# A change to a kernel

A Trainium2 kernel in raw Bass for eight cores. Each change is traced through the code before it is run; then its result is given, and at the end why.

## The inputs

From the reference program:

~~~python
kernel_name = 'mk_seq_postln_d1_jaxref_1024_51e3da'
def setup_inputs(seed: int = 0):
    np.random.seed(seed)
    _w = jnp.asarray
    def _L0_attn_setup():
        import jax, jax.numpy as jnp
        import numpy as np
        from jax import lax
        BATCH, LENGTH, D_MODEL = (2, 2048, 1024)
        D_STATE, D_CONV, D_INNER = (16, 4, 2048)
        key = jax.random.key(seed)
        ks = jax.random.split(key, 9)
        s = 0.02
        return {'x': jax.random.normal(ks[0], (BATCH, LENGTH, D_MODEL), jnp.float32), 'W_in': jax.random.normal(ks[1], (D_MODEL, 2 * D_INNER), jnp.float32) * s, 'conv_w': jax.random.normal(ks[2], (D_INNER, 1, D_CONV), jnp.float32) * s, 'conv_b': jax.random.normal(ks[3], (D_INNER,), jnp.float32) * s, 'W_xproj': jax.random.normal(ks[4], (D_INNER, 2 * D_STATE), jnp.float32) * s, 'W_dt': jax.random.normal(ks[5], (D_INNER, D_INNER), jnp.float32) * s, 'b_dt': jax.random.normal(ks[6], (D_INNER,), jnp.float32) * s, 'A_log': jnp.log(jnp.arange(1, D_STATE + 1, dtype=jnp.float32)), 'D_param': jnp.ones((D_INNER,), jnp.float32), 'W_out': jax.random.normal(ks[7], (D_INNER, D_MODEL), jnp.float32) * s}
    _L0_attn_in = _L0_attn_setup()
    def _L0_ffn_setup():
        import jax, jax.numpy as jnp
        import numpy as np
        TOP_K = 2
        key = jax.random.key(seed)
        ks = jax.random.split(key, 8)
        B, S, D = (2, 2048, 1024)
        N_r, N_s = (16, 2)
        u = jax.random.normal(ks[0], (B, S, D), dtype=jnp.float32)
        centroids = jax.random.normal(ks[1], (N_r, D), dtype=jnp.float32)
        expert_biases = jnp.zeros((N_r,), dtype=jnp.float32)
        Wr = jax.random.normal(ks[2], (N_r, D, D), dtype=jnp.float32) * (1.0 / np.sqrt(D))
        br = jax.random.normal(ks[3], (N_r, D), dtype=jnp.float32) * 0.01
        Ws = jax.random.normal(ks[4], (N_s, D, D), dtype=jnp.float32) * (1.0 / np.sqrt(D))
        bs = jax.random.normal(ks[5], (N_s, D), dtype=jnp.float32) * 0.01
        return {'u': u, 'centroids': centroids, 'expert_biases': expert_biases, 'Wr': Wr, 'br': br, 'Ws': Ws, 'bs': bs}
    _L0_ffn_in = _L0_ffn_setup()
    _d = {
        "L0_attn_x": _L0_attn_in["x"],
        "L0_attn_W_in": _L0_attn_in["W_in"],
        "L0_attn_conv_w": _L0_attn_in["conv_w"],
        "L0_attn_conv_b": _L0_attn_in["conv_b"],
        "L0_attn_W_xproj": _L0_attn_in["W_xproj"],
        "L0_attn_W_dt": _L0_attn_in["W_dt"],
        "L0_attn_b_dt": _L0_attn_in["b_dt"],
        "L0_attn_A_log": _L0_attn_in["A_log"],
        "L0_attn_D_param": _L0_attn_in["D_param"],
        "L0_attn_W_out": _L0_attn_in["W_out"],
        "L0_ffn_centroids": _L0_ffn_in["centroids"],
        "L0_ffn_expert_biases": _L0_ffn_in["expert_biases"],
        "L0_ffn_Wr": _L0_ffn_in["Wr"],
        "L0_ffn_br": _L0_ffn_in["br"],
        "L0_ffn_Ws": _L0_ffn_in["Ws"],
        "L0_ffn_bs": _L0_ffn_in["bs"],
    }
    _x0 = _d["L0_attn_x"]
    _d["L0_attn_x"] = jax.random.normal(jax.random.fold_in(jax.random.key(seed), 1), (4, 4096, 1024), dtype=_x0.dtype)
    del _x0
    return _d
~~~

## The kernel

This version passes the check below. Parts that the changes do not touch are left out, as marked.

~~~python
import contextlib
import numpy as np
import concourse.bass as bass
import concourse.mybir as mybir
from concourse.bass_utils import run_bass_kernel_spmd
F32 = mybir.dt.float32
BF16 = mybir.dt.bfloat16
U8 = mybir.dt.uint8
ALU = mybir.AluOpType
AF = mybir.ActivationFunctionType
AX = mybir.AxisListType
D = 1024
C2 = 2048
NST = 16
# ... lines 15 to 37 stand in the diff
_CHAINED = _Chained()
class Ctr:
    def __init__(self, es, nc, name):
        self.sem = es.enter_context(nc.semaphore(name))
# ... lines 42 to 49 left out
_CHAIN_OPS = {
# ... lines 51 to 55 left out
    "select", "copy_predicated", "reciprocal", "activation", "copy", "mul", "add", "square",
# ... lines 57 to 62 left out
    def wait_ge(self, sem, v):
        return self._e.wait_ge(sem, v)
    def dma_start(self, *a, **k):
        self._e.wait_ge(self._c.sem, self._c.n)
        inst = self._e.dma_start(*a, **k)
        inst.then_inc(self._c.sem, 16)
        self._c.n += 16
        return _CHAINED
# ... lines 71 to 85 left out
class Chain:
# ... lines 87 to 89 left out
    def wait_ge(self, sem, v):
        return self._e.wait_ge(sem, v)
    def dma_start(self, *a, **k):
        return self._e.dma_start(*a, **k)
    def __getattr__(self, name):
# ... lines 95 to 99 left out
                inst.then_inc(self._c.sem, 1)
                self._c.n += 1
                return _CHAINED
            return wrap
# ... lines 104 to 143 stand in the diff
    nc._es = es
    dm = lambda n, s, t, k="ExternalInput": nc.dram_tensor(n, s, t, kind=k).ap()
    xT = dm("xT", [D, TV], F32)
    flag = dm("flag", [128, 1], F32)
    W_inx = dm("W_inx", [16, 128, 2 * 8 * 128], F32)
    convd = dm("convd", [8, 128, 2 * 4 * 128], F32)
    W_dtx = dm("W_dtx", [8, 128, 2 * CT * 128], F32)
    W_xp = dm("W_xp", [128, CT * 32], F32)
    cols = dm("cols", [128, 3 * CT + NST], F32)
    W_out = dm("W_out", [C2, D], F32)
    centT = dm("centT", [D, NST], F32)
    eb = dm("eb", [NST], F32)
    WrT = dm("WrT", [NEXP, D, D], F32)
    br = dm("br", [NEXP, D], F32)
    WsT = dm("WsT", [2, D, D], F32)
    bs = dm("bs", [2, D], F32)
# ... lines 160 to 168 stand in the diff
    sb = lambda n, s, t: es.enter_context(nc.sbuf_tensor(n, s, t))
    sid128 = sb("sid128", [128, 128], F32)
    PP = es.enter_context(nc.psum_tensor("PP", [128, 4096], F32))
    pb = [PP[:, i * 512:(i + 1) * 512] for i in range(8)]
    esF = contextlib.ExitStack()
    sf = lambda n, s, t: esF.enter_context(nc.sbuf_tensor(n, s, t))
# ... lines 175 to 180 stand in the diff
    wcv = [sf(f"wcv{i}", [128, 2 * 4 * 128], BF16) for i in range(NCV)]
    wdt = [sf(f"wdt{i}", [128, 2 * CT * 128], BF16) for i in range(NDT)]
    xiraw = sf("xiraw", [128, CT * (TA + 3)], BF16)
# ... lines 184 to 211 stand in the diff
    s_init = S("s_init")
    s_negA = S("s_negA")
    s_expA = S("s_expA")
    s_x = [S(f"s_x{i}") for i in range(2)]
# ... lines 216 to 221 stand in the diff
    s_u = S("s_u")
    s_xib = S("s_xib")
# ... lines 224 to 247 stand in the diff
                ge.wait_ge(s_mm, USE[key] + 1)
            ge.dma_start(
# ... lines 250 to 280 stand in the diff
        sy.dma_start(out=sid128[:], in_=id128f).then_inc(s_const, 16)
# ... lines 282 to 325 stand in the diff
                te.wait_ge(s_x[k % 2], 16 * (k // 2 + 1))
                te.wait_ge(s_wx[j % NX], 16 * (j // NX + 1))
                for c in range(2):
                    for q in range(8):
                        mm = te.matmul(b[:, c * TA:(c + 1) * TA],
                                       wx[j % NX][:, (c * 8 + q) * 128:(c * 8 + q + 1) * 128],
                                       xb[k % 2][:, q * TA:(q + 1) * TA],
                                       start=(q == 0), stop=(q == 7))
                mm.then_inc(s_mm, 1)
            if kind == "cv":
                j = SLOT[key]
                te.wait_ge(s_ev, USE[("xi", k, p)] + 1)
                te.wait_ge(s_halo, k + 1)
                te.wait_ge(s_wcv[j % NCV], 16 * (j // NCV + 1))
                for c in range(2):
                    for tap in range(4):
                        mm = te.matmul(b[:, c * TA:(c + 1) * TA],
                                       wcv[j % NCV][:, (c * 4 + tap) * 128:(c * 4 + tap + 1) * 128],
                                       xr3[:, 2 * p + c, tap:tap + TA],
                                       start=(tap == 0), stop=(tap == 3))
# ... lines 346 to 367 stand in the diff
            for s in range(NSTEP):
                for key in stage_at(k, s):
                    run(key)
                if k >= 0 and is_real(k):
                    r = k * NSTEP + s - NR0
# ... lines 373 to 388 stand in the diff
            b = bank(key)
            se.wait_ge(s_mm, i + 1)
            if kind == "xi":
# ... lines 392 to 405 stand in the diff
                                        in_=b[:, c * TA:(c + 1) * TA],
                                        func=AF.Identity, bias=cvb_c[:, ct:ct + 1])
                ins.then_inc(s_ev, 1)
# ... lines 409 to 580 stand in the diff
    cS = Ctr(es, nc, "cS")
    cT = Ctr(es, nc, "cT")
    cA = Ctr(es, nc, "cA")
# ... lines 584 to 587 left out
    def emit(_):
# ... lines 589 to 596 left out
        te = nc.tensor
        ve = Chain(nc.vector, cV)
        se = Chain(nc.scalar, cA)
        ge = DmaQ(nc.gpsimd, cL)
        sy = DmaQ(nc.sync, cS)
# ... lines 602 to 629 left out
        def ph_barrier():
            for eng in (te, ve, se, ge, sy):
# ... lines 632 to 637 left out
        def emit_ln(in_b, out_b, W, sq_b, stat, mu_bc, rs_bc):
# ... lines 639 to 647 left out
            for dt_i in range(DT):
                cT.inc(te.matmul(pb[b1][0:1, 0:W], ones1[:], i3[:, dt_i, :],
# ... lines 650 to 652 left out
            for dt_i in range(DT):
                cT.inc(te.matmul(pb[b2][0:1, 0:W], ones1[:], sq3[:, dt_i, :],
# ... lines 655 to 657 left out
            cV.inc(ve.tensor_scalar_mul(stat[0:1, 0 * TC:0 * TC + W], pb[b1][0:1, 0:W], 1.0 / D))
            cV.inc(ve.tensor_scalar_mul(stat[0:1, 1 * TC:1 * TC + W], pb[b2][0:1, 0:W], 1.0 / D))
# ... lines 660 to 671 left out
            cV.inc(ve.tensor_scalar(stat[0:1, 4 * TC:4 * TC + W], stat[0:1, 4 * TC:4 * TC + W], -1.0, 3.0,
                                    ALU.mult, ALU.add))
# ... lines 674 to 677 left out
            cT.inc(te.matmul(pb[b1][:, 0:W], onesr[:], stat[0:1, 0 * TC:0 * TC + W],
                             start=True, stop=True), 1)
            cT.inc(te.matmul(pb[b2][:, 0:W], onesr[:], stat[0:1, 4 * TC:4 * TC + W],
# ... lines 681 to 683 left out
            mu3 = pb[b1][:, 0:W].rearrange("p (o t) -> p o t", o=1).broadcast_to([128, DT, W])
            rs3 = pb[b2][:, 0:W].rearrange("p (o t) -> p o t", o=1).broadcast_to([128, DT, W])
            o3 = out_b.rearrange("p (d t) -> p d t", t=W)
            cV.inc(ve.tensor_tensor(o3, i3, mu3, ALU.subtract))
            cV.inc(ve.tensor_tensor(o3, o3, rs3, ALU.mult))
# ... lines 689 to 697 left out
        neginf = sb("neginf", [128, NST], F32)
        scent = sb("scent", [128, DT * NST], BF16)
        u_b = sb("u_b", [128, CT * TA], F32)
        sres_b = sb("sres_b", [128, CT * TA], F32)
        d_b = sb("d_b", [128, CT * TA], F32)
        du_b = sb("du_b", [128, CT * TA], F32)
        cS.inc(sy.dma_start(out=bsum_c[:],
                            in_=bs[0].rearrange("(c p) -> p c", p=128),
                            allow_slow_non_contiguous=True), 16)
        cS.inc(sy.dma_start(out=bs_t[:],
                            in_=bs[1].rearrange("(c p) -> p c", p=128),
                            allow_slow_non_contiguous=True), 16)
        cS.inc(sy.dma_start(out=eb_col[:], in_=eb.rearrange("(n o) -> n o", o=1)), 16)
        cS.inc(sy.dma_start(out=sid16[:], in_=id16f), 16)
        cL.inc(ge.dma_start(out=scent[:].rearrange("p (k c) -> p k c", c=NST),
# ... lines 713 to 739 left out
        cL.inc(ge.dma_start(out=wout[:].rearrange("p (k c) -> p k c", c=D),
                            in_=W_out.rearrange("(k p) c -> p k c", p=128)), 16)
# ... lines 742 to 766 left out
        for cc in range(NCC):
# ... lines 768 to 790 left out
            sy.wait_ge(cV.sem, u2_V)
# ... lines 792 to 852 left out
        cA.inc(se.activation(out=gates_rb[:], in_=gates_r[:], func=AF.Copy))
        sy.wait_ge(cA.sem, cA.n)
        cS.inc(sy.dma_start(out=gates_hbm, in_=gates_r[:]), 16)
# ... lines 856 to 867 left out
        cL.inc(ge.dma_start(out=wbr[:], in_=br), 16)
# ... lines 869 to 875 left out
        def gbc_chain(tch, grp):
            par = grp % 2
            buf = gbc2_b[par]
            if gbc_cons[par]:
                sy.wait_ge(cV.sem, gbc_cons[par])
# ... lines 881 to 884 left out
            for k in [1, 2, 4, 8, 16, 32, 64]:
                sy.wait_ge(cS.sem, cS.n)
                cS.inc(sy.dma_start(out=buf[k:2 * k, :], in_=buf[0:k, :]), 16)
            gbc_S[par] = cS.n
        for tch in range(NCC):
# ... lines 890 to 896 left out
            def load_wr(e, wi_):
                if wr_freeT[wi_]:
                    ge.wait_ge(cT.sem, wr_freeT[wi_])
# ... lines 900 to 918 left out
            for ei, e in enumerate(experts):
# ... lines 920 to 943 left out
                last = (ei == len(experts) - 1)
# ... lines 945 to 965 left out
            sy.wait_ge(cV.sem, cV.n)
# ... lines 967 to 969 left out
            sy.wait_ge(cV.sem, out_V)
# ... lines 971 to 973 left out
            sy.wait_ge(cV.sem, cV.n)
        sy.wait_ge(cS.sem, cS.n)
# ... lines 976 to 980 left out
def kernel(L0_attn_x, L0_attn_W_in, L0_attn_conv_w, L0_attn_conv_b,
# ... lines 982 to 985 left out
    B = x.shape[0]
# ... lines 987 to 989 left out
    convd = np.zeros((8, 128, 2, 4, 128), np.float32)
# ... lines 991 to 995 left out
    W_inx = cc(W_in.transpose(2, 1, 3, 0, 4)).reshape(16, 128, 2 * 8 * 128)
    W_dt = np.asarray(L0_attn_W_dt).reshape(CT, 128, 8, 2, 128)
    W_dtx = cc(W_dt.transpose(2, 1, 3, 0, 4)).reshape(8, 128, 2 * CT * 128)
    W_xp = cc(np.asarray(L0_attn_W_xproj).reshape(CT, 128, 32).transpose(1, 0, 2)).reshape(128, CT * 32)
# ... lines 1000 to 1005 left out
    common = dict(
        W_inx=W_inx, convd=convd.reshape(8, 128, 1024), W_dtx=W_dtx, W_xp=W_xp, cols=colv,
# ... lines 1008 to 1031 left out
~~~

## The check

Each version is built for the chip and then run in the instruction-level simulator with its race detector on. The run must end, and the outputs must be finite and agree with the reference within bounds. A version can fail by a data race, a semaphore race, a deadlock, NaN or inf, wrong values, a read of memory that it has not written, or a refusal by the build. The simulator fills memory that was never written with NaN and refuses most reads of bytes that still belong to an earlier tile.

## Change 1, to the kernel above

~~~diff
--- before.py
+++ after.py
@@ -15,23 +15,25 @@
 TV = 4096
 TH = 2048
 TA = 256
-TAp = TA + 1
 NK = TV // TA
 PK = TH // TA
-HC = 8
-HW = HC * TA
-HWp = HC * TAp
-NSTEP = 2 * NST
+QC = 4
+QW = QC * TA
+NSTEP = 4 * NST
+NQ = 4 * NK
+NR0 = PK * NSTEP
+NS = NK * NSTEP
 TC = 512
 NCC = TH // TC
 CT = C2 // 128
 DT = D // 128
 NEXP = 16
 EPS = 1e-5
-NBC = 6
 NX = 3
 NCV = 2
 NDT = 2
+NB = 3
+NY = 2
 class _Chained:
     def then_inc(self, *a):
         return self
@@ -104,40 +106,58 @@
         return fn
 def is_real(k):
     return k >= PK
+def dt_step(c):
+    return 32 + (29 * c) // 16
 def stage_at(k, s):
     out = []
     if k + 1 < NK:
-        if s % 2 == 1 and s < 16:
-            out.append(("xi", k + 1, s // 2))
-        if s % 2 == 0 and 2 <= s <= 16:
-            out.append(("cv", k + 1, s // 2 - 1))
-        if s == 18:
+        if s % 3 == 0 and s < 24:
+            out.append(("xi", k + 1, s // 3))
+        if s % 3 == 2 and s < 26:
+            out.append(("cv", k + 1, s // 3))
+        if s == 30:
             out.append(("bc", k + 1, 0))
-        if s % 2 == 0 and 18 <= s <= 30:
-            out.append(("dt", k + 1, (s - 18) // 2))
-        if s == 31:
-            out.append(("dt", k + 1, 7))
-    if k >= 0 and is_real(k):
-        if s in (5, 7, 9, 11):
-            out.append(("rs", k, (s - 5) // 2))
-        if s in (21, 23, 25, 27):
-            out.append(("rs", k, 4 + (s - 21) // 2))
+        for c in range(CT):
+            if s == dt_step(c):
+                out.append(("dt", k + 1, c))
+    if k >= 0 and is_real(k) and s % 3 == 1 and s < 24:
+        out.append(("rs", k, s // 3))
     return out
-def bank_use_numbers():
-    use, ring = {}, {"x": 0, "cv": 0, "dt": 0}
-    slot = {}
+def weight_of(key):
+    kind, k, p = key
+    if kind == "xi":
+        return ("x", p)
+    if kind == "rs":
+        return ("x", 8 + p)
+    if kind == "cv":
+        return ("cv", p)
+    if kind == "dt" and p % 2 == 0:
+        return ("dt", p // 2)
+    return None
+def number_stages():
+    use, slot, last, at = {}, {}, {}, {}
+    ring = {"x": 0, "cv": 0, "dt": 0}
     n = 0
     for k in range(-1, NK):
         for s in range(NSTEP):
             for key in stage_at(k, s):
                 use[key] = n
+                at[key] = (k, s)
                 n += 1
-                r = {"xi": "x", "rs": "x", "cv": "cv", "dt": "dt"}.get(key[0])
-                if r:
-                    slot[key] = ring[r]
-                    ring[r] += 1
-    return use, slot
-USE, SLOT = bank_use_numbers()
+                w = weight_of(key)
+                if w:
+                    slot[key] = ring[w[0]]
+                    ring[w[0]] += 1
+                if key[0] == "dt" and key[2] % 2 == 1:
+                    slot[key] = slot[("dt", key[1], key[2] - 1)]
+                if key in slot:
+                    r = {"xi": "x", "rs": "x"}.get(key[0], key[0])
+                    last[(r, slot[key])] = key
+    return use, slot, last, at
+USE, SLOT, LAST, AT = number_stages()
+DEPTH = {"x": NX, "cv": NCV, "dt": NDT}
+def decay_slot(st):
+    return st % 3 if st < NR0 else st % 2
 def build_nc():
     nc = bass.Bass("TRN2", target_bir_lowering=False)
     es = contextlib.ExitStack()
@@ -160,9 +180,13 @@
     id16f = dm("id16f", [16, 16], F32)
     id128f = dm("id128f", [128, 128], F32)
     spk = "Internal"
+    wbx = dm("wbx", [16, 128, 2 * 8 * 128], BF16, spk)
+    wbc = dm("wbc", [8, 128, 2 * 4 * 128], BF16, spk)
+    wbd = dm("wbd", [8, 128, 2 * CT * 128], BF16, spk)
     g_sp = dm("g_sp", [NK, 128, CT * TA], BF16, spk)
     u2_sp = dm("u2_sp", [NCC, 128, DT * TC], F32, spk)
     bc_hbm = dm("bc_hbm", [NK, 32, TA], F32, spk)
+    b0_hbm = dm("b0_hbm", [NK, NST], F32, spk)
     ffnin_sp = dm("ffnin_sp", [NCC, 128, DT * TC], F32, spk)
     gates_hbm = dm("gates_hbm", [16, TH], F32, spk)
     oT = dm("oT", [D, TH], F32, "ExternalOutput")
@@ -175,6 +199,7 @@
     flag_col = sf("flag_col", [128, 1], F32)
     colt = sf("colt", [128, 3 * CT + NST], F32)
     negA = sf("negA", [128, NST], F32)
+    zero4 = sf("zero4", [128, QC], F32)
     wxp = sf("wxp", [128, CT * 32], BF16)
     xb = [sf(f"xb{i}", [128, 8 * TA], BF16) for i in range(2)]
     wx = [sf(f"wx{i}", [128, 2 * 8 * 128], BF16) for i in range(NX)]
@@ -184,28 +209,29 @@
     xib = sf("xib", [128, CT * TA], BF16)
     u_b = [sf(f"u{i}", [128, CT * TA], F32) for i in range(2)]
     d_b = [sf(f"d{i}", [128, CT * TA], F32) for i in range(2)]
-    sres = sf("sres", [128, HW], F32)
-    du = sf("du", [128, HW], F32)
-    dA_b = [sf(f"dA{i}", [128, HWp], F32) for i in range(2)]
-    dBu = sf("dBu", [128, HWp], F32)
-    h_b = sf("h", [128, HWp], F32)
-    ym = [sf(f"ym{i}", [128, HW], F32) for i in range(2)]
-    bcl = [sf(f"bcl{i}", [128, 2 * TA], F32) for i in range(NBC)]
+    sres = sf("sres", [128, CT * TA], F32)
+    du = [sf(f"du{i}", [128, QW], F32) for i in range(2)]
+    dBu = [sf(f"dBu{i}", [128, QW], F32) for i in range(NB)]
+    h_b = [sf(f"h{i}", [128, QW], F32) for i in range(2)]
+    ym = [sf(f"ym{i}", [128, QW], F32) for i in range(NY)]
+    bcl = [sf(f"bcl{i}", [128, 2 * TA], F32) for i in range(NST)]
     bcst = [sf(f"bcst{i}", [32, TA], F32) for i in range(2)]
-    g_b = sf("g", [128, HW], BF16)
-    carry = sf("carry", [128, 2 * NST * HC], F32)
+    b0t = [sf(f"b0t{i}", [128, NST], F32) for i in range(2)]
+    g_b = [sf(f"g{i}", [128, QW], BF16) for i in range(2)]
+    carry = sf("carry", [128, NSTEP * QC], F32)
+    zt = [sf(f"zt{i}", [128, NST * QC], F32) for i in range(2)]
+    wt = sf("wt", [128, NST * QC], F32)
+    hc = [sf(f"hc{i}", [128, NST * QC], F32) for i in range(2)]
     cvb_c = colt[:, 0:CT]
     bdt_c = colt[:, CT:2 * CT]
     Dp_c = colt[:, 2 * CT:3 * CT]
     Alog = colt[:, 3 * CT:3 * CT + NST]
+    ct3 = lambda ap: ap.rearrange("p (c t) -> p c t", t=TA)
+    nc4 = lambda ap: ap.rearrange("p (n c) -> p n c", c=QC)
     xr3 = xiraw[:].rearrange("p (c n) -> p c n", n=TA + 3)
-    dA3 = [t[:].rearrange("p (c n) -> p c n", n=TAp) for t in dA_b]
-    dBu3 = dBu[:].rearrange("p (c n) -> p c n", n=TAp)
-    h3 = h_b[:].rearrange("p (c n) -> p c n", n=TAp)
-    du3 = du[:].rearrange("p (c t) -> p c t", t=TA)
-    ym3 = [t[:].rearrange("p (c t) -> p c t", t=TA) for t in ym]
-    d3 = [[d_b[i][:, hf * HW:(hf + 1) * HW].rearrange("p (c t) -> p c t", t=TA)
-           for hf in range(2)] for i in range(2)]
+    dec = [PP[:, i * QW:(i + 1) * QW] for i in range(3)]
+    YB = PP[:, 2 * QW:3 * QW]
+    quarter = lambda buf, qd: buf[:, qd * QW:(qd + 1) * QW]
     S = lambda n: es.enter_context(nc.semaphore(n))
     s_const = S("s_const")
     s_wxp = S("s_wxp")
@@ -216,6 +242,8 @@
     s_wx = [S(f"s_wx{i}") for i in range(NX)]
     s_wcv = [S(f"s_wcv{i}") for i in range(NCV)]
     s_wdt = [S(f"s_wdt{i}") for i in range(NDT)]
+    s_wst = {r: [S(f"s_wst_{r}{i}") for i in range(DEPTH[r])] for r in ("x", "cv", "dt")}
+    s_wres = S("s_wres")
     s_mm = S("s_mm")
     s_ev = S("s_ev")
     s_halo = S("s_halo")
@@ -224,24 +252,36 @@
     s_d = S("s_d")
     s_sr = S("s_sr")
     s_bcw = S("s_bcw")
-    s_bc = [S(f"s_bc{i}") for i in range(NBC)]
+    s_b0w = S("s_b0w")
+    s_b0 = [S(f"s_b0{i}") for i in range(2)]
+    s_bc = [S(f"s_bc{i}") for i in range(NST)]
     s_dA = S("s_dA")
     s_pad = S("s_pad")
     s_car = S("s_car")
     s_du = S("s_du")
+    s_z = S("s_z")
+    s_e = S("s_e")
+    s_pb = S("s_pb")
+    s_hc = S("s_hc")
     s_dbu = S("s_dbu")
     s_scan = S("s_scan")
     s_ym = S("s_ym")
     s_ya = S("s_ya")
     s_cb = S("s_cb")
     s_g = S("s_g")
-    s_gst = S("s_gst")
-    NR0 = PK * NSTEP
-    NS = NK * NSTEP
+    s_gst = [S(f"s_gst{i}") for i in range(2)]
+    s_w = {"x": s_wx, "cv": s_wcv, "dt": s_wdt}
+    wslot = {"x": wx, "cv": wcv, "dt": wdt}
+    wsrc = {"x": W_inx, "cv": convd, "dt": W_dtx}
+    wbf = {"x": wbx, "cv": wbc, "dt": wbd}
+    lead_stores = {r: [0] * DEPTH[r] for r in DEPTH}
+    for key in SLOT:
+        if key[1] == 0 and weight_of(key):
+            r = weight_of(key)[0]
+            lead_stores[r][SLOT[key] % DEPTH[r]] += 1
     def bank(key):
-        return pb[4 + USE[key] % 4]
+        return pb[6 + USE[key] % 2]
     def pool_front(ge):
-        ge.dma_start(out=wxp[:], in_=W_xp).then_inc(s_wxp, 16)
         def load_x(k):
             if k >= 2:
                 key = ("rs", k - 2, 7) if is_real(k - 2) else ("xi", k - 2, 7)
@@ -250,31 +290,86 @@
                 out=xb[k % 2][:].rearrange("p (q t) -> p q t", t=TA),
                 in_=xT.rearrange("(q p) t -> p q t", p=128)[:, :, k * TA:(k + 1) * TA],
             ).then_inc(s_x[k % 2], 16)
+        def cast_weights(key):
+            r, i = weight_of(key)
+            j, dep = SLOT[key], DEPTH[weight_of(key)[0]]
+            if j >= dep:
+                ge.wait_ge(s_mm, USE[LAST[(r, j - dep)]] + 1)
+                ge.wait_ge(s_wst[r][j % dep], 16 * (j // dep))
+            ge.dma_start(out=wslot[r][j % dep][:], in_=wsrc[r][i]).then_inc(s_w[r][j % dep], 16)
+        def cast_u(k):
+            if k >= 1:
+                ge.wait_ge(s_mm, USE[("dt", k - 1, CT - 1)] + 1)
+            for qd in range(4):
+                ge.wait_ge(s_u, 4 * k + qd + 1)
+                ge.tensor_copy(quarter(xib, qd), quarter(u_b[k % 2], qd)).then_inc(s_xib, 1)
+        def prepare(q):
+            k, qd = q // 4, q % 4
+            ge.wait_ge(s_d, q + 1)
+            ge.wait_ge(s_u, q + 1)
+            if q >= 2:
+                ge.wait_ge(s_dbu, NST * (q - 1))
+                ge.wait_ge(s_hc, q - 1)
+            ge.tensor_tensor(du[q % 2][:], quarter(d_b[k % 2], qd), quarter(u_b[k % 2], qd),
+                             ALU.mult).then_inc(s_du, 1)
+            d0 = ct3(quarter(d_b[k % 2], qd))[:, :, 0:1].rearrange("p c o -> p o c")
+            ge.tensor_tensor(nc4(zt[q % 2][:]), d0.broadcast_to([128, NST, QC]),
+                             negA[:].rearrange("p (n o) -> p n o", o=1).broadcast_to([128, NST, QC]),
+                             ALU.mult).then_inc(s_z, 1)
+        def carry_in(q):
+            k, qd = q // 4, q % 4
+            ge.wait_ge(s_e, q + 1)
+            if q >= 4:
+                ge.wait_ge(s_car, NST * (q - 3))
+            ge.wait_ge(s_b0[k % 2], 16 * (k // 2 + 1))
+            ge.wait_ge(s_du, q + 1)
+            if q >= 1:
+                ge.wait_ge(s_hc, q)
+            w = slice(qd * NST * QC, (qd + 1) * NST * QC)
+            ge.tensor_tensor(zt[q % 2][:], zt[q % 2][:], carry[:, w], ALU.mult).then_inc(s_pb, 1)
+            du0 = ct3(du[q % 2][:])[:, :, 0:1].rearrange("p c o -> p o c")
+            ge.tensor_tensor(nc4(wt[:]), du0.broadcast_to([128, NST, QC]),
+                             b0t[k % 2][:].rearrange("p (n o) -> p n o", o=1)
+                             .broadcast_to([128, NST, QC]), ALU.mult).then_inc(s_pb, 1)
+            ge.wait_ge(s_pb, 2 * (q + 1))
+            if q >= 2:
+                ge.wait_ge(s_pad, NST * (q - 1))
+            ge.tensor_tensor(hc[q % 2][:], zt[q % 2][:], wt[:], ALU.add).then_inc(s_hc, 1)
+        ge.dma_start(out=wxp[:], in_=W_xp).then_inc(s_wxp, 16)
         load_x(0)
-        x_use = {SLOT[q]: q for q in SLOT if q[0] in ("xi", "rs")}
-        cv_use = {SLOT[q]: q for q in SLOT if q[0] == "cv"}
-        dt_use = {SLOT[q]: q for q in SLOT if q[0] == "dt"}
-        for k in range(-1, NK):
-            for s in range(NSTEP):
-                for key in stage_at(k, s):
-                    if key[0] in ("xi", "rs"):
-                        j = SLOT[key]
-                        if j >= NX:
-                            ge.wait_ge(s_mm, USE[x_use[j - NX]] + 1)
-                        src = W_inx[key[2] + (8 if key[0] == "rs" else 0)]
-                        ge.dma_start(out=wx[j % NX][:], in_=src).then_inc(s_wx[j % NX], 16)
-                    if key[0] == "cv":
-                        j = SLOT[key]
-                        if j >= NCV:
-                            ge.wait_ge(s_mm, USE[cv_use[j - NCV]] + 1)
-                        ge.dma_start(out=wcv[j % NCV][:], in_=convd[key[2]]).then_inc(s_wcv[j % NCV], 16)
-                    if key[0] == "dt":
-                        j = SLOT[key]
-                        if j >= NDT:
-                            ge.wait_ge(s_mm, USE[dt_use[j - NDT]] + 1)
-                        ge.dma_start(out=wdt[j % NDT][:], in_=W_dtx[key[2]]).then_inc(s_wdt[j % NDT], 16)
-            if k + 2 < NK:
+        load_x(1)
+        lead = sorted((key for key in SLOT if key[1] == 0 and weight_of(key)), key=lambda q: USE[q])
+        for s in range(NSTEP):
+            for key in lead:
+                if max(0, AT[key][1] - 8) == s:
+                    cast_weights(key)
+            if s == 28:
+                cast_u(0)
+        for p in range(8):
+            ge.dma_start(out=wbx[8 + p], in_=W_inx[8 + p]).then_inc(s_wres, 16)
+        ge.wait_ge(s_negA, 1)
+        ge.wait_ge(s_init, 5)
+        prepare(0)
+        carry_in(0)
+        for st in range(NS):
+            k, s = st // NSTEP, st % NSTEP
+            q, n = st // NST, st % NST
+            if s == 28 and k + 1 < NK:
+                cast_u(k + 1)
+            if s == 40 and k + 2 < NK:
                 load_x(k + 2)
+            ge.wait_ge(s_bc[n], 16 * (k + 1))
+            ge.wait_ge(s_du, q + 1)
+            if st >= NB:
+                ge.wait_ge(s_scan, st - NB + 1)
+            ge.tensor_tensor(ct3(dBu[st % NB][:])[:, :, 1:TA], ct3(du[q % 2][:])[:, :, 1:TA],
+                             bcl[n][:, 1:TA].rearrange("p (o t) -> p o t", o=1)
+                             .broadcast_to([128, QC, TA - 1]), ALU.mult).then_inc(s_dbu, 1)
+            if q + 1 < NQ:
+                if n == 8:
+                    prepare(q + 1)
+                if n == 13:
+                    carry_in(q + 1)
     def sp_front(sy):
         sy.dma_start(out=colt[:], in_=cols).then_inc(s_const, 16)
         sy.dma_start(out=flag_col[:], in_=flag).then_inc(s_const, 16)
@@ -282,44 +377,89 @@
         def store_bc(k):
             sy.wait_ge(s_ev, USE[("bc", k, 0)] + 1)
             sy.dma_start(out=bc_hbm[k], in_=bcst[k % 2][:]).then_inc(s_bcw, 16)
+            sy.dma_start(out=b0_hbm[k].rearrange("(n o) -> n o", o=1),
+                         in_=bcst[k % 2][0:NST, 0:1]).then_inc(s_b0w, 16)
+        def load_b0(k):
+            sy.wait_ge(s_b0w, 16 * (k + 1))
+            if k >= 2:
+                sy.wait_ge(s_hc, 4 * (k - 1))
+            sy.dma_start(out=b0t[k % 2][:], in_=b0_hbm[k:k + 1, :].broadcast_to([128, NST])
+                         ).then_inc(s_b0[k % 2], 16)
+        def load_bc(k, n):
+            sy.wait_ge(s_bcw, 16 * (k + 1))
+            if k >= 1:
+                last = (k - 1) * NSTEP + 3 * NST + n
+                if last >= NR0:
+                    sy.wait_ge(s_ym, last - NR0 + 1)
+                else:
+                    sy.wait_ge(s_dbu, last + 1)
+            if is_real(k):
+                sy.dma_start(
+                    out=bcl[n][:].rearrange("p (j t) -> p j t", t=TA),
+                    in_=bc_hbm[k].rearrange("(j n) t -> n j t", n=NST)[n:n + 1]
+                    .broadcast_to([128, 2, TA])).then_inc(s_bc[n], 16)
+            else:
+                sy.dma_start(out=bcl[n][:, 0:TA],
+                             in_=bc_hbm[k][n:n + 1, :].broadcast_to([128, TA])
+                             ).then_inc(s_bc[n], 16)
         def store_g(q):
-            r = q - 2 * PK
+            r = q - 4 * PK
             sy.wait_ge(s_g, r + 1)
-            sy.dma_start(out=g_sp[q // 2][:, (q % 2) * HW:(q % 2 + 1) * HW],
-                         in_=g_b[:]).then_inc(s_gst, 16)
-        store_bc(0)
+            sy.dma_start(out=quarter(g_sp[q // 4], q % 4), in_=g_b[r % 2][:]).then_inc(s_gst[r % 2], 16)
+        def keep_weights(key):
+            r, i = weight_of(key)
+            j, dep = SLOT[key], DEPTH[weight_of(key)[0]]
+            sy.wait_ge(s_w[r][j % dep], 16 * (j // dep + 1))
+            sy.dma_start(out=wbf[r][i], in_=wslot[r][j % dep][:]).then_inc(s_wst[r][j % dep], 16)
+        def load_weights(key):
+            r, i = weight_of(key)
+            j, dep = SLOT[key], DEPTH[weight_of(key)[0]]
+            sy.wait_ge(s_mm, USE[LAST[(r, j - dep)]] + 1)
+            if key[0] == "rs":
+                sy.wait_ge(s_wres, 128)
+            sy.dma_start(out=wslot[r][j % dep][:], in_=wbf[r][i]).then_inc(s_w[r][j % dep], 16)
+        issue = {}
+        for key in sorted(SLOT, key=lambda q: USE[q]):
+            if weight_of(key) and key[1] > 0:
+                r = weight_of(key)[0]
+                pk, ps = AT[LAST[(r, SLOT[key] - DEPTH[r])]]
+                at = (0, 0) if pk < 0 else (pk, ps + 1) if ps + 1 < NSTEP else (pk + 1, 0)
+                issue.setdefault(at, []).append(key)
+        for s in range(NSTEP):
+            for key in stage_at(-1, s):
+                if weight_of(key):
+                    keep_weights(key)
+            if s == 32:
+                store_bc(0)
+                load_b0(0)
+                for n in range(NST):
+                    load_bc(0, n)
+        for r in DEPTH:
+            for i in range(DEPTH[r]):
+                sy.wait_ge(s_wst[r][i], 16 * lead_stores[r][i])
         for st in range(NS):
             k, s = st // NSTEP, st % NSTEP
-            n = s % NST
-            if s == 26 and k + 1 < NK:
-                store_bc(k + 1)
-            if s == 0:
-                sy.wait_ge(s_bcw, 16 * (k + 1))
-            if st >= NBC:
-                if st - NBC >= NR0:
-                    sy.wait_ge(s_ym, st - NBC - NR0 + 1)
-                else:
-                    sy.wait_ge(s_dbu, st - NBC + 1)
-            slot = bcl[st % NBC]
-            if is_real(k):
-                sy.dma_start(
-                    out=slot[:].rearrange("p (j t) -> p j t", t=TA),
-                    in_=bc_hbm[k].rearrange("(j n) t -> n j t", n=NST)[n:n + 1]
-                    .broadcast_to([128, 2, TA])).then_inc(s_bc[st % NBC], 16)
-            else:
-                sy.dma_start(out=slot[:, 0:TA],
-                             in_=bc_hbm[k][n:n + 1, :].broadcast_to([128, TA])
-                             ).then_inc(s_bc[st % NBC], 16)
-            e = st - 1 - NBC
-            if e >= NR0 and e % NST == NST - 1:
-                store_g(e // NST)
-        store_g(2 * NK - 1)
+            q, n = st // NST, st % NST
+            for key in issue.get((k, s), []):
+                load_weights(key)
+            if k + 1 < NK:
+                if s == 32:
+                    store_bc(k + 1)
+                if s == 34:
+                    load_b0(k + 1)
+                if s >= 49:
+                    load_bc(k + 1, s - 49)
+            if s == 0 and k >= 1:
+                load_bc(k, NST - 1)
+            if n == 2 and q - 1 >= 4 * PK:
+                store_g(q - 1)
+        store_g(NQ - 1)
     def pe_front(te):
         def run(key):
             kind, k, p = key
             i = USE[key]
-            if i >= 4:
-                te.wait_ge(s_ev, i - 3)
+            if i >= 2:
+                te.wait_ge(s_ev, i - 1)
             b = bank(key)
             if kind in ("xi", "rs"):
                 j = SLOT[key]
@@ -346,22 +486,21 @@
                 mm.then_inc(s_mm, 1)
             if kind == "bc":
                 te.wait_ge(s_wxp, 16)
-                te.wait_ge(s_xib, 2 * (k + 1))
+                te.wait_ge(s_xib, 4 * (k + 1))
                 for q in range(CT):
                     mm = te.matmul(b[0:32, 0:TA], wxp[:, q * 32:(q + 1) * 32],
                                    xib[:, q * TA:(q + 1) * TA],
                                    start=(q == 0), stop=(q == CT - 1))
                 mm.then_inc(s_mm, 1)
             if kind == "dt":
-                j = SLOT[key]
-                te.wait_ge(s_xib, 2 * (k + 1))
+                j, c = SLOT[key], p % 2
+                te.wait_ge(s_xib, 4 * (k + 1))
                 te.wait_ge(s_wdt[j % NDT], 16 * (j // NDT + 1))
-                for c in range(2):
-                    for q in range(CT):
-                        mm = te.matmul(b[:, c * TA:(c + 1) * TA],
-                                       wdt[j % NDT][:, (c * CT + q) * 128:(c * CT + q + 1) * 128],
-                                       xib[:, q * TA:(q + 1) * TA],
-                                       start=(q == 0), stop=(q == CT - 1))
+                for q in range(CT):
+                    mm = te.matmul(b[:, 0:TA],
+                                   wdt[j % NDT][:, (c * CT + q) * 128:(c * CT + q + 1) * 128],
+                                   xib[:, q * TA:(q + 1) * TA],
+                                   start=(q == 0), stop=(q == CT - 1))
                 mm.then_inc(s_mm, 1)
         te.wait_ge(s_const, 48)
         for k in range(-1, NK):
@@ -373,16 +512,17 @@
                     n = s % NST
                     te.wait_ge(s_ym, r + 1)
                     if n == 0 and r >= NST:
-                        te.wait_ge(s_cb, 8 * (r // NST))
-                    for zb in range(4):
-                        mm = te.matmul(pb[zb], sid128[:], ym[r % 2][:, zb * 512:(zb + 1) * 512],
+                        te.wait_ge(s_g, r // NST)
+                    for zb in range(2):
+                        mm = te.matmul(YB[:, zb * 512:(zb + 1) * 512], sid128[:],
+                                       ym[r % NY][:, zb * 512:(zb + 1) * 512],
                                        start=(n == 0), stop=(n == NST - 1))
                     mm.then_inc(s_ya, 1)
     def act_front(se):
         se.wait_ge(s_const, 48)
         se.activation(out=negA[:], in_=Alog, func=AF.Exp).then_inc(s_expA, 1)
         se.wait_ge(s_negA, 1)
-        se.wait_ge(s_init, 4)
+        se.wait_ge(s_init, 5)
         def evac(key):
             kind, k, p = key
             i = USE[key]
@@ -392,14 +532,14 @@
                 if k >= 1:
                     se.wait_ge(s_mm, USE[("cv", k - 1, p)] + 1)
                     se.wait_ge(s_halo, k + 1)
-                se.activation(out=xr3[:, 2 * p:2 * p + 2, 3:3 + TA],
-                              in_=b.rearrange("p (c t) -> p c t", t=TA),
+                se.activation(out=xr3[:, 2 * p:2 * p + 2, 3:3 + TA], in_=ct3(b),
                               func=AF.Copy).then_inc(s_ev, 1)
             if kind == "cv":
                 if k >= 2:
-                    se.wait_ge(s_du, 2 * (k - 1))
+                    se.wait_ge(s_du, 4 * (k - 1))
+                    se.wait_ge(s_xib, 4 * (k - 1))
                     if is_real(k - 2):
-                        se.wait_ge(s_cb, 8 * 2 * (k - 2 - PK + 1))
+                        se.wait_ge(s_cb, 16 * (k - 2 - PK + 1))
                 for c in range(2):
                     ct = 2 * p + c
                     ins = se.activation(out=u_b[k % 2][:, ct * TA:(ct + 1) * TA],
@@ -409,172 +549,164 @@
             if kind == "bc":
                 if k >= 2:
                     se.wait_ge(s_bcw, 16 * (k - 1))
+                    se.wait_ge(s_b0w, 16 * (k - 1))
                 se.activation(out=bcst[k % 2][:], in_=b[0:32, 0:TA], func=AF.Copy).then_inc(s_ev, 1)
             if kind == "dt":
                 if k >= 2:
-                    se.wait_ge(s_du, 2 * (k - 1))
+                    se.wait_ge(s_z, 4 * (k - 1))
                     se.wait_ge(s_dA, (k - 1) * NSTEP)
-                for c in range(2):
-                    ct = 2 * p + c
-                    ins = se.activation(out=d_b[k % 2][:, ct * TA:(ct + 1) * TA],
-                                        in_=b[:, c * TA:(c + 1) * TA],
-                                        func=AF.Exp, bias=bdt_c[:, ct:ct + 1])
-                ins.then_inc(s_ev, 1)
+                se.activation(out=d_b[k % 2][:, p * TA:(p + 1) * TA], in_=b[:, 0:TA],
+                              func=AF.Exp, bias=bdt_c[:, p:p + 1]).then_inc(s_ev, 1)
             if kind == "rs":
-                r = 2 * (k - PK) + p // 4
-                if r >= 1:
-                    se.wait_ge(s_g, r)
-                q = p % 4
-                se.activation(out=sres[:, q * 512:(q + 1) * 512], in_=b,
+                if k > PK:
+                    se.wait_ge(s_g, 4 * (k - 1 - PK) + p // 2 + 1)
+                se.activation(out=sres[:, p * 512:(p + 1) * 512], in_=b,
                               func=AF.Copy).then_inc(s_ev, 1)
         def silu_u(k):
             se.wait_ge(s_ev, USE[("cv", k, 7)] + 1)
-            if k >= 1:
-                se.wait_ge(s_mm, USE[("dt", k - 1, 7)] + 1)
-            for hf in range(2):
-                w = slice(hf * HW, (hf + 1) * HW)
-                se.activation(out=xib[:, w], in_=u_b[k % 2][:, w], func=AF.Silu).then_inc(s_xib, 1)
-            se.wait_ge(s_xib, 2 * (k + 1))
-            for hf in range(2):
-                w = slice(hf * HW, (hf + 1) * HW)
-                se.activation(out=u_b[k % 2][:, w], in_=u_b[k % 2][:, w], func=AF.Silu).then_inc(s_u, 1)
+            for qd in range(4):
+                se.activation(out=quarter(u_b[k % 2], qd), in_=quarter(u_b[k % 2], qd),
+                              func=AF.Silu).then_inc(s_u, 1)
             if k + 1 < NK:
                 se.wait_ge(s_mm, USE[("cv", k, 7)] + 1)
                 se.activation(out=xr3[:, :, 0:3], in_=xr3[:, :, TA:TA + 3],
                               func=AF.Copy).then_inc(s_halo, 1)
-        def softplus(k, hf):
-            w = slice(hf * HW, (hf + 1) * HW)
-            se.wait_ge(s_ev, USE[("dt", k, 4 * hf + 3)] + 1)
-            se.activation(out=d_b[k % 2][:, w], in_=d_b[k % 2][:, w], func=AF.Ln,
+        def silu_res(k, qd):
+            se.wait_ge(s_ev, USE[("rs", k, 2 * qd + 1)] + 1)
+            se.activation(out=quarter(sres, qd), in_=quarter(sres, qd), func=AF.Silu).then_inc(s_sr, 1)
+        def softplus(k, qd):
+            se.wait_ge(s_ev, USE[("dt", k, 4 * qd + 3)] + 1)
+            se.activation(out=quarter(d_b[k % 2], qd), in_=quarter(d_b[k % 2], qd), func=AF.Ln,
                           bias=1.0).then_inc(s_d, 1)
-        def silu_res(k, hf):
-            se.wait_ge(s_ev, USE[("rs", k, 4 * hf + 3)] + 1)
-            se.activation(out=sres[:], in_=sres[:], func=AF.Silu).then_inc(s_sr, 1)
+        def first_decay(q):
+            se.wait_ge(s_z, q + 1)
+            se.activation(out=zt[q % 2][:], in_=zt[q % 2][:], func=AF.Exp).then_inc(s_e, 1)
         def decay(st):
+            k, q, n = st // NSTEP, st // NST, st % NST
+            b = decay_slot(st)
+            if n == 0:
+                se.wait_ge(s_d, q + 1)
+            if st >= NR0 + 2:
+                se.wait_ge(s_ym, st - NR0 - 1)
+                se.wait_ge(s_car, st - 1)
+            elif st >= NR0:
+                se.wait_ge(s_scan, max(t for t in range(NR0) if decay_slot(t) == b) + 1)
+            elif st >= 3:
+                se.wait_ge(s_scan, st - 2)
+            if st >= NR0:
+                se.activation(out=ct3(dec[b])[:, :, 0:1],
+                              in_=zero4[:].rearrange("p (c o) -> p c o", o=1), func=AF.Copy)
+            se.activation(out=ct3(dec[b])[:, :, 1:TA],
+                          in_=ct3(quarter(d_b[k % 2], q % 4))[:, :, 1:TA],
+                          func=AF.Exp, scale=negA[:, n:n + 1]).then_inc(s_dA, 1)
+        def keep_carry(st):
             k, s = st // NSTEP, st % NSTEP
-            hf, n = s // NST, s % NST
-            if n == 0:
-                se.wait_ge(s_d, 2 * k + hf + 1)
-            if st >= 2:
-                se.wait_ge(s_scan, st - 1)
-            se.activation(out=dA3[st % 2][:, :, 1:TAp], in_=d3[k % 2][hf], func=AF.Exp,
-                          scale=negA[:, n:n + 1]).then_inc(s_dA, 1)
-        def keep_carry(st):
-            s = st % NSTEP
             se.wait_ge(s_scan, st + 1)
+            if st >= NR0:
+                se.wait_ge(s_ym, st - NR0 + 1)
             if st >= NSTEP:
-                se.wait_ge(s_pad, st - NSTEP + 1)
-            se.activation(out=carry[:, s * HC:(s + 1) * HC].rearrange("p (c o) -> p c o", o=1),
-                          in_=h3[:, :, TA:TAp], func=AF.Copy).then_inc(s_car, 1)
+                se.wait_ge(s_hc, st // NST + 1)
+            src = dec[decay_slot(st)] if st >= NR0 else h_b[st % 2][:]
+            se.activation(out=carry[:, s * QC:(s + 1) * QC].rearrange("p (c o) -> p c o", o=1),
+                          in_=ct3(src)[:, :, TA - 1:TA], func=AF.Copy,
+                          scale=(flag_col[:] if k == PK - 1 else 1.0)).then_inc(s_car, 1)
         def give_carry(st):
-            k, s = st // NSTEP, st % NSTEP
-            if st >= 1:
-                se.wait_ge(s_scan, st)
-            if st >= NSTEP:
-                se.wait_ge(s_car, st - NSTEP + 1)
-            se.activation(out=dBu3[:, :, 0:1],
-                          in_=carry[:, s * HC:(s + 1) * HC].rearrange("p (c o) -> p c o", o=1),
-                          func=AF.Copy,
-                          scale=(flag_col[:] if k == PK else 1.0)).then_inc(s_pad, 1)
-        for s in range(NSTEP):
-            for key in stage_at(-1, s):
-                evac(key)
-            if s == 17:
-                silu_u(0)
-            if s == 25:
-                softplus(0, 0)
-        softplus(0, 1)
-        decay(0)
-        give_carry(0)
-        for st in range(NS):
-            k, s = st // NSTEP, st % NSTEP
-            if st + 1 < NS:
-                decay(st + 1)
+            q, n = st // NST, st % NST
+            if st >= NB:
+                se.wait_ge(s_scan, st - NB + 1)
+            se.wait_ge(s_hc, q + 1)
+            se.activation(out=ct3(dBu[st % NB][:])[:, :, 0:1],
+                          in_=hc[q % 2][:, n * QC:(n + 1) * QC].rearrange("p (c o) -> p c o", o=1),
+                          func=AF.Copy).then_inc(s_pad, 1)
+        def dense(k, s):
             for key in stage_at(k, s):
                 evac(key)
             if k + 1 < NK:
-                if s == 17:
+                if s == 26:
                     silu_u(k + 1)
-                if s == 25:
-                    softplus(k + 1, 0)
-                if s == 31:
-                    softplus(k + 1, 1)
-            if is_real(k):
-                if s == 13:
+                for qd in range(4):
+                    if s == dt_step(4 * qd + 3) + 1:
+                        softplus(k + 1, qd)
+            if k >= 0 and is_real(k):
+                if s == 12:
                     silu_res(k, 0)
-                if s == 28:
                     silu_res(k, 1)
+                if s == 26:
+                    silu_res(k, 2)
+                    silu_res(k, 3)
+        for s in range(NSTEP):
+            dense(-1, s)
+        first_decay(0)
+        decay(0)
+        decay(1)
+        decay(2)
+        give_carry(0)
+        give_carry(1)
+        for st in range(NS):
+            k, s = st // NSTEP, st % NSTEP
+            q, n = st // NST, st % NST
             keep_carry(st)
-            if st + 1 < NS:
-                give_carry(st + 1)
+            if st + 3 < NR0:
+                decay(st + 3)
+            if NR0 - 2 <= st < NS - 2:
+                decay(st + 2)
+            if st + 2 < NS:
+                give_carry(st + 2)
+            dense(k, s)
+            if n == 11 and q + 1 < NQ:
+                first_decay(q + 1)
     def dve_front(ve):
         ve.memset(xr3[:, :, 0:3], 0.0).then_inc(s_halo, 1)
-        ve.memset(dA3[0][:, :, 0:1], 0.0).then_inc(s_init, 1)
-        ve.memset(dA3[1][:, :, 0:1], 0.0).then_inc(s_init, 1)
+        for i in range(3):
+            ve.memset(ct3(dec[i])[:, :, 0:1], 0.0).then_inc(s_init, 1)
         ve.memset(carry[:], 0.0).then_inc(s_init, 1)
+        ve.memset(zero4[:], 0.0).then_inc(s_init, 1)
         ve.wait_ge(s_expA, 1)
         ve.tensor_scalar_mul(negA[:], negA[:], -1.0).then_inc(s_negA, 1)
-        ve.memset(g_b[:], 0.0).then_inc(s_init, 1)
         def combine(q):
-            k, hf, r = q // 2, q % 2, q - 2 * PK
+            k, qd, r = q // 4, q % 4, q - 4 * PK
             ve.wait_ge(s_ya, NST * (r + 1))
-            for c in range(HC):
-                ct = hf * HC + c
+            for c in range(QC):
+                ct = qd * QC + c
                 ve.scalar_tensor_tensor(
-                    out=ym[1][:, c * TA:(c + 1) * TA],
+                    out=YB[:, c * TA:(c + 1) * TA],
                     in0=u_b[k % 2][:, ct * TA:(ct + 1) * TA],
                     scalar=Dp_c[:, ct:ct + 1],
-                    in1=PP[:, c * TA:(c + 1) * TA],
+                    in1=YB[:, c * TA:(c + 1) * TA],
                     op0=ALU.mult, op1=ALU.add).then_inc(s_cb, 1)
-            ve.wait_ge(s_cb, 8 * (r + 1))
+            ve.wait_ge(s_cb, QC * (r + 1))
             ve.wait_ge(s_sr, r + 1)
-            if r >= 1:
-                ve.wait_ge(s_gst, 16 * r)
-            ve.tensor_tensor(g_b[:], ym[1][:], sres[:], ALU.mult).then_inc(s_g, 1)
+            if r >= 2:
+                ve.wait_ge(s_gst[r % 2], 16 * (r // 2))
+            ve.tensor_tensor(g_b[r % 2][:], YB, quarter(sres, qd), ALU.mult).then_inc(s_g, 1)
         for st in range(NS):
-            k, s = st // NSTEP, st % NSTEP
-            hf, n = s // NST, s % NST
-            q = 2 * k + hf
+            k, q, n = st // NSTEP, st // NST, st % NST
             r = st - NR0
-            if n == 0:
-                ve.wait_ge(s_u, 2 * (k + 1))
-                ve.wait_ge(s_d, q + 1)
-                if st >= 1:
-                    ve.wait_ge(s_dbu, st)
-                ve.tensor_tensor(du[:], d_b[k % 2][:, hf * HW:(hf + 1) * HW],
-                                 u_b[k % 2][:, hf * HW:(hf + 1) * HW], ALU.mult).then_inc(s_du, 1)
-            slot = bcl[st % NBC]
-            bview = slot[:, 0:TA].rearrange("p (o t) -> p o t", o=1).broadcast_to([128, HC, TA])
-            cview = slot[:, TA:2 * TA].rearrange("p (o t) -> p o t", o=1).broadcast_to([128, HC, TA])
-            ve.wait_ge(s_bc[st % NBC], 16 * (st // NBC + 1))
-            ve.wait_ge(s_du, q + 1)
-            if st >= 1:
-                ve.wait_ge(s_scan, st)
-            ve.tensor_tensor(dBu3[:, :, 1:TAp], du3, bview, ALU.mult).then_inc(s_dbu, 1)
+            b = decay_slot(st)
             ve.wait_ge(s_dbu, st + 1)
             ve.wait_ge(s_dA, st + 1)
             ve.wait_ge(s_pad, st + 1)
-            if st >= 1:
-                ve.wait_ge(s_car, st)
-            if r >= 1:
-                ve.wait_ge(s_ym, r)
-            ve.tensor_tensor_scan(out=h_b[:], data0=dA_b[st % 2][:], data1=dBu[:], initial=0.0,
+            if st >= 2 and r < 0:
+                ve.wait_ge(s_car, st - 1)
+            hout = dec[b] if r >= 0 else h_b[st % 2][:]
+            ve.tensor_tensor_scan(out=hout, data0=dec[b], data1=dBu[st % NB][:], initial=0.0,
                                   op0=ALU.mult, op1=ALU.add).then_inc(s_scan, 1)
-            if r >= 1 and n == 0:
+            if r >= NST and n == 0:
                 combine(q - 1)
             if r >= 0:
                 ve.wait_ge(s_scan, st + 1)
-                if r >= 2:
-                    ve.wait_ge(s_ya, r - 1)
-                if n <= 1 and r >= NST:
-                    ve.wait_ge(s_g, r // NST)
-                ve.tensor_tensor(ym3[r % 2], h3[:, :, 1:TAp], cview, ALU.mult).then_inc(s_ym, 1)
-        combine(2 * NK - 1)
+                if r >= NY:
+                    ve.wait_ge(s_ya, r - NY + 1)
+                ve.tensor_tensor(ct3(ym[r % NY][:]), ct3(dec[b]),
+                                 bcl[n][:, TA:2 * TA].rearrange("p (o t) -> p o t", o=1)
+                                 .broadcast_to([128, QC, TA]), ALU.mult).then_inc(s_ym, 1)
+        combine(NQ - 1)
     def front_done(e):
-        e.wait_ge(s_gst, 16 * 2 * (NK - PK))
+        for i in range(2):
+            e.wait_ge(s_gst[i], 16 * 2 * (NK - PK))
         e.wait_ge(s_car, NS)
         e.wait_ge(s_ya, NS - NR0)
-        e.wait_ge(s_g, 2 * (NK - PK))
+        e.wait_ge(s_g, 4 * (NK - PK))
         e.wait_ge(s_mm, len(USE))
         e.wait_ge(s_ev, len(USE))
     cL = Ctr(es, nc, "cL")
~~~

### Trace

1. The diff in order.
   - Constants: `HC`, `HW`, `HWp`, `TAp`, `NBC` go. `QC=4`, `QW=1024`, `NSTEP=64`, `NQ=64`, `NR0=512`, `NS=1024`, `NB=3`, `NY=2` arrive.
   - Schedule: `stage_at`, `number_stages`, `LAST`, `AT`, `decay_slot` (three slots in the lead, two in the real half).
   - DRAM: `wbx`, `wbc`, `wbd`, `b0_hbm`.
   - SBUF: `zero4`, full-width `sres`, two `du`, three `dBu`, two `h_b`, two quarter `ym`, sixteen `bcl`, `b0t`, two `g_b`, `zt`, `wt`, `hc`; `dA_b` goes.
   - PSUM: `dec` on banks 0-5, `YB` on banks 4-5, stage banks 6-7.
   - Semaphores: `s_wst`, `s_wres`, `s_b0w`, `s_b0`, `s_z`, `s_e`, `s_pb`, `s_hc`, sixteen `s_bc`, two `s_gst`.
   - Queues: gpsimd does the casts, `du`, `dBu` and the entry carry; SP stores and reloads bf16 weights; ACT writes decays to PSUM; DVE scans in place and combines in `YB`.

2. SBUF before the change, bytes per partition, all front tensors alive together in `esF` plus `sid128`. `sid128` 512, `flag_col` 4, `colt` 256, `negA` 64: 836. `wxp` 1024, `xb` 8192, `wx` 12288, `wcv` 4096, `wdt` 16384: 42820. `xiraw` 16*259*2 = 8288 and `xib` 8192: 59300. `u` 32768 and `d` 32768: 124836. `sres` 8192, `du` 8192, `dA` 2*8224 = 16448, `dBu` 8224, `h` 8224: 174116. `ym` 16384, `bcl` 6*2048 = 12288, `bcst` 2048, `g` 4096, `carry` 1024: 209956. The Trainium skill's SBUF page gives 224 KiB active less 16 KiB of DMA descriptor scratch, about 208 KiB, or 212992 bytes. The old version fits with 3036 bytes left.

3. SBUF after. Is the growth paid for by the removals? The same base with `zero4` 16 is 852. The five weight and input buffers bring 42836, `xiraw` and `xib` 59316, `u` and `d` 124852. `sres` at `CT * TA` fp32 is 16384: 141236. `du` 2*4096: 149428. `dBu` 3*4096: 161716. `h` 8192: 169908. `ym` 8192: 178100. `bcl = [... for i in range(NST)]` is 16*2048 = 32768: 210868. `bcst` 2048: 212916. `b0t` 128: 213044. `g` 4096: 217140. `carry` 64*4*4 = 1024: 218164. `zt` 512, `wt` 256, `hc` 512: 219444.

4. Cross-check by differences: +16 (`zero4`), +8192 (`sres`), -16448 (`dA`), +4064 (`dBu`), -32 (`h`), -8192 (`ym`), +20480 (`bcl`), +128, +1280. The sum is +9488, and 209956 + 9488 = 219444. That is 6452 bytes above 212992. No `sf` tensor is released before `esF` closes, so nothing overlaps. A builder without the descriptor scratch (229376 bytes) would accept it, but this kernel issues many DMAs from gpsimd, whose descriptor rings are what the scratch holds.

5. Operands, should it fit. gpsimd computes on `du`, `zt`, `wt`, `hc`, `carry`, `b0t`, `bcl`, `dBu`, `u_b`, `d_b`, `xib` and `negA`: all SBUF, so no PSUM rule is broken. The scan takes `dec[b]` from PSUM and `dBu` from SBUF; `ym` takes `dec` and `bcl`; `combine` takes `u_b` and `YB`, then `YB` and `sres`. Each has one PSUM tensor input, and the PSUM outputs are fp32.

6. PSUM banks. At steps 512 and 513 `decay` waits `s_scan` for the last lead step with that slot: slot 0 is step 510, slot 1 is step 511. Lead carries read `h_b`, not `dec`. For step 514, `s_ym` >= 1 and `s_car` >= 513 cover slot 0's product and carry read at step 512. `YB` shares banks with `dec[2]`, last read by scan 509; the first accumulation waits `s_ym` >= 1, behind scan 512. Later quarters wait `s_g`, which follows the combine. Stage banks alternate 6 and 7 with `te.wait_ge(s_ev, i - 1)`, covering evacuation i-2.

7. Column zero. Lead scans leave `dec` untouched, so the memset zeros persist. Real scans overwrite column 0, and ACT rewrites it from `zero4` just before the exp. That copy has no increment of its own; the next activation on the same queue increments `s_dA`, and ScalarE's queue is strict FIFO by the skill's PSUM page. `s_init` reaches 3 + 1 + 1 = 5, matching the waits.

8. Entry carry. For q=4, `carry_in` waits `s_car` >= 16, covering steps 0 to 15, its own columns at qd=0. `keep_carry(64)` waits `s_hc` >= 5, after the q=4 read. `hc[q % 2]` waits `s_pad` >= 16(q-1). `prepare` waits `s_dbu` and `s_hc` for q-2, which frees `du` and `zt`. The flag scale moves to steps 448-511, just before k=8 reads them. The algebra exp(d0*A)*carry + du0*B0 is the first recurrence term, and the scan starts from it because the decay at column 0 is zero.

9. Weights and lead order. dt weights for c=0 and 2 are cast at s=24 and s=27, `cast_u(0)` comes at 28, and the c=4 weight at 31 waits for the c=1 matmul, whose inputs precede it. SP stores each lead slot before gpsimd recycles it through `s_wst`. Later reloads follow `s_mm` of `LAST`, and `rs` also waits `s_wres` 128. No cycle appears.

10. `bcl` reuse: `load_bc(k+1, n)` at s=49+n waits for step 48+n of block k, the slot's last reader. The `b0t` reload at k=2 waits `s_hc` >= 4, the end of block 0. Both close.

11. Weighing. No ordering or value fault was found in the printed lines. The allocation total is certain on every schedule and is met before any instruction runs: 219444 bytes against 212992. The forecast is that the build refuses the kernel for lack of SBUF space, the sixteen `bcl` slots and the doubled `sres` being the cause. The remaining doubt is whether the descriptor scratch is withheld in this build.

Verdict before the run: the build refuses it (chance of passing: 23 in 100).

### Result

The version was refused by the build.

~~~text
AssertionError: ran out of SBUF while allocating tensor bcst1 (dt.float32[32, 256]); need 1024B, have 896B (base=228448, top=229344)
  line 1157, in kernel: nc = build_nc()
  line 218, in build_nc: bcst = [sf(f"bcst{i}", [32, TA], F32) for i in range(2)]
  line 198, in <lambda>: sf = lambda n, s, t: esF.enter_context(nc.sbuf_tensor(n, s, t))
~~~

## Trying a fix

Step 4 found this shortage. At `bcst1`, base=228448 against top=229344 leaves 896 bytes for 1024; that buffer and the printed tensors behind it need 7552, so a repair must free 6656. Cutting one 4096-byte `dBu` slot and one `ym` slot frees 8192 without changing precision.

~~~diff
--- before.py
+++ after.py
@@ -33,6 +33,6 @@
 NCV = 2
 NDT = 2
-NB = 3
-NY = 2
+NB = 2
+NY = 1
 class _Chained:
     def then_inc(self, *a):
~~~

The last front tensor should end at 227808, 1536 bytes below the top. Both rings' waits follow `NB` and `NY`: `give_carry(st + 2)` then needs only the scan that `keep_carry(st)` awaited, and each `ym` write waits for the preceding accumulation. The new risk is a deadlock from tighter coupling, but each stage needs only earlier steps' evacuations and weights. An ordering fault hidden by the refused build is the larger doubt. Chance of passing: 72 in 100.

The patched version stopped with an error in the simulator.

~~~text
RuntimeError: Attempt to update semaphore #109 s_wx2 but it's being used by a software dma
~~~

### A second try, on top of the first

The first fault is gone: the first try's allocation fits, and a fault that the refused build hid now shows. The message rejects an update of `s_wx2` because a software DMA uses that semaphore. `cast_weights` issues lead casts from gpsimd and increments `s_w[r][j % dep]`; `load_weights` issues reloads from SP, a hardware queue, and increments the same semaphore. The lead uses x turns 0 to 7; turn 8 is the first SP reload and maps to slot 2. The change set this off with `then_inc` on `s_w` in `load_weights`; `s_wcv` and `s_wdt` have the same slip. A repair needs separate reload semaphores, their counts starting after each slot's `lead_stores`, and PE waiting on whichever DMA filled the slot. Moving reloads to gpsimd would undo the intended split.

~~~diff
--- before.py
+++ after.py
@@ -244,4 +244,5 @@
     s_wdt = [S(f"s_wdt{i}") for i in range(NDT)]
     s_wst = {r: [S(f"s_wst_{r}{i}") for i in range(DEPTH[r])] for r in ("x", "cv", "dt")}
+    s_wl = {r: [S(f"s_wl_{r}{i}") for i in range(DEPTH[r])] for r in ("x", "cv", "dt")}
     s_wres = S("s_wres")
     s_mm = S("s_mm")
@@ -280,4 +281,10 @@
             r = weight_of(key)[0]
             lead_stores[r][SLOT[key] % DEPTH[r]] += 1
+    def weights_in(key):
+        r = {"xi": "x", "rs": "x"}.get(key[0], key[0])
+        i, turn = SLOT[key] % DEPTH[r], SLOT[key] // DEPTH[r] + 1
+        if key[1] == 0:
+            return s_w[r][i], 16 * turn
+        return s_wl[r][i], 16 * (turn - lead_stores[r][i])
     def bank(key):
         return pb[6 + USE[key] % 2]
@@ -418,5 +425,5 @@
             if key[0] == "rs":
                 sy.wait_ge(s_wres, 128)
-            sy.dma_start(out=wslot[r][j % dep][:], in_=wbf[r][i]).then_inc(s_w[r][j % dep], 16)
+            sy.dma_start(out=wslot[r][j % dep][:], in_=wbf[r][i]).then_inc(s_wl[r][j % dep], 16)
         issue = {}
         for key in sorted(SLOT, key=lambda q: USE[q]):
@@ -465,5 +472,5 @@
                 j = SLOT[key]
                 te.wait_ge(s_x[k % 2], 16 * (k // 2 + 1))
-                te.wait_ge(s_wx[j % NX], 16 * (j // NX + 1))
+                te.wait_ge(*weights_in(key))
                 for c in range(2):
                     for q in range(8):
@@ -477,5 +484,5 @@
                 te.wait_ge(s_ev, USE[("xi", k, p)] + 1)
                 te.wait_ge(s_halo, k + 1)
-                te.wait_ge(s_wcv[j % NCV], 16 * (j // NCV + 1))
+                te.wait_ge(*weights_in(key))
                 for c in range(2):
                     for tap in range(4):
@@ -496,5 +503,5 @@
                 j, c = SLOT[key], p % 2
                 te.wait_ge(s_xib, 4 * (k + 1))
-                te.wait_ge(s_wdt[j % NDT], 16 * (j // NDT + 1))
+                te.wait_ge(*weights_in(key))
                 for q in range(CT):
                     mm = te.matmul(b[:, 0:TA],
~~~

Each weight semaphore now has one kind of DMA: `s_w` the gpsimd casts, `s_wl` the SP reloads. All turns with `key[1] == 0` come first in each ring, so subtracting `lead_stores` gives the first reload count 16; odd `dt` keys share their even key's turn. Seven semaphores are added. A wrong count would deadlock PE or race, but the numbering closes. The main doubt is the steady state, which the simulator had barely reached. Chance of passing: 77 in 100.

The patched version passed the check.

The pass confirms both patches together: the allocation fits, and no weight semaphore mixes casts with reloads. The split adds no wait; the smaller rings cost a `dBu` slot and the `ym` overlap with its accumulation. It cures both faults for the check; it was not run on a chip. Narrowing `sres` to BF16 would also free 8192 bytes, with more rounding. "needs only the scan" omits `give_carry`'s `s_hc` wait, and "needs only earlier steps' evacuations and weights" omits the matmuls' waits on `s_x`, `s_halo` and `s_xib`.

## Why change 1 failed

By the Trainium skill's SBUF page, tensors alive together must fit in what the descriptor scratch leaves of each partition. Six `bcl` slots and a half-width `sres` kept the old front inside that limit.

The second rule comes from the simulator's message: a semaphore used by software DMAs may not be updated by another kind of producer. Before the change gpsimd issued every weight load, so each weight semaphore had one kind.

On a chip. The build refuses this version, so no program exists and nothing reaches a chip.

The trace in hindsight. The forecast was right, and steps 2 to 4 decided it; their sums, 209956 and 219444, recount correctly.

The margin was slightly different in the allocator: step 4 has 6452 bytes too many, while the message's base and top give 6656, since the base carries 172 bytes beyond the scratch, likely padding and small reservations, and the top lies 32 lower. The result settles the doubt of steps 4 and 11: the build does withhold about 16 KiB.

Step 9 followed the order of the weight loads but did not ask which queue increments `s_w`, so the second fault escaped the trace. Steps 5 to 10 were not run in this version. The patched version keeps the code of step 7, and it passed.

To carry over. When a change multiplies or widens buffers in a kernel already near the limit, sum all simultaneously live SBUF tensors per partition against 224 KiB less the 16 KiB descriptor scratch, and leave a few hundred bytes spare: here the allocator's margin was 204 bytes tighter than the sum. When it moves a load to another queue, check that no semaphore used by software DMAs is also updated by another kind of producer.
